# Gated cross-attention and block-quantized GELU feed-forward, each added to the input

A Trainium2 kernel in raw Bass, and a series of changes to it. Each change is traced through the code, then its result is given.

For each batch the kernel normalizes the last rows of `x`, attends from them to `ctx_in` under a causal mask, gives the earlier rows the mean of the values, and adds the gated result to `xt`. A feed-forward then runs over eight row tiles in two groups of four: layer norm, quantization in blocks of 32, `fc`, `ACT.Gelu`, quantization again, `proj`, and a gated add back into `xt`. The quantizers keep the exponent of each block's absolute maximum, add a large constant scaled by it so that the sum rounds to the block's step, and subtract the constant again. Sync and ScalarE issue the loads (Sync also the stores), GpSimd adds the attention residual and forms the norm factors, TensorE does products and transposes, ScalarE activations and PSUM copies, VectorE statistics, quantization and final sums. A prologue covers batch 0's attention and the start of its feed-forward, a `Fori` on each engine overlaps one batch's feed-forward with the next one's attention, and semaphores with counts linear in the batch order the hand-overs inside it.

## The inputs

The reference program's inputs, by name, type and shape:

~~~text
x: float32 [4, 1024, 256]
ctx_1024: float32 [4, 154, 256]
g_xattn: float32 [1]
g_ffn: float32 [1]
L0_xattn_Wq: float32 [256, 256]
L0_xattn_bq: float32 [256]
L0_xattn_Wk: float32 [256, 256]
L0_xattn_bk: float32 [256]
L0_xattn_Wv: float32 [256, 256]
L0_xattn_bv: float32 [256]
L0_xattn_Wo: float32 [256, 256]
L0_xattn_bo: float32 [256]
L0_ffn_w_fc: float32 [1024, 256]
L0_ffn_b_fc: float32 [1024]
L0_ffn_w_proj: float32 [256, 1024]
L0_ffn_b_proj: float32 [256]
~~~

## The kernel

This version passes the check below.

~~~python
from contextlib import ExitStack
import concourse.bass as bass
from concourse import mybir
ALU = mybir.AluOpType
ACT = mybir.ActivationFunctionType
AX = mybir.AxisListType
F32 = mybir.dt.float32
BF16 = mybir.dt.bfloat16
I32 = mybir.dt.int32
P = 128
EXPONENT = 0x7F800000
TINY = 2.0 ** -126
ROUND_BF16 = 24.0
ROUND_F32 = 1.5 * 2.0 ** 20
MASKED = -1.0e11
EPS = 1e-5
def build(nc, x, ctx_in, g_xattn, g_ffn, Wq, bq, Wk, bk, Wv, bv, Wo, bo, w_fc, b_fc, w_proj, b_proj, out):
    B, S, D = x.shape
    CTX = ctx_in.shape[1]
    HID = w_fc.shape[0]
    BLK = 32
    HEADS, DH = 16, 16
    KC = D // P
    XB, HB = D // BLK, HID // BLK
    HC = HID // P
    T = S // P
    GT = 4
    NG = T // GT
    HALF = HID // 2
    HG = HEADS // 4
    VG = 4 * DH
    RB = -(-CTX // 32)
    ROWS = RB * 32
    R1 = CTX - P
    FIRST = S - CTX
    U = P - R1
    assert KC == 2 and NG == 2 and HC == 8 and HG == 4 and FIRST == (T - 2) * P + U
    UNITS = [(rb, list(range(HG))) for rb in range(RB - 1)] + [(RB - 1, [0, 1]), (RB - 1, [2, 3])]
    NU = len(UNITS)
    KEYS = [min(32 * (rb + 1), CTX) for rb, _ in UNITS]
    SCORES = [(rb, par) for rb in range(RB) for par in range(2)]
    NS = len(SCORES)
    BKEYS = [min(32 * (rb + 1), CTX) for rb in range(RB)]
    def prob_at(rb, hg):
        return HG * sum(BKEYS[:rb]) + hg * BKEYS[rb]
    with ExitStack() as stack:
        def sb(name, shape, dt=F32):
            return stack.enter_context(nc.sbuf_tensor(name, shape, dt))
        def ps(name, shape, dt=F32):
            return stack.enter_context(nc.psum_tensor(name, shape, dt))
        def sem(name):
            return stack.enter_context(nc.semaphore(name))
        ident_b = sb("ident_b", [P, P], BF16)
        ident_f = sb("ident_f", [P, P])
        fold = sb("fold", [P, 32])
        head_mask = sb("head_mask", [P, 4])
        query_mask = sb("query_mask", [P, 4])
        causal = sb("causal", [P, 32], BF16)
        first_causal, first_query = sb("first_causal", [P, 32], BF16), sb("first_query", [P, 4])
        inv_ctx = sb("inv_ctx", [P, 1])
        minus_half = sb("minus_half", [P, GT])
        minus_one = sb("minus_one", [P, GT])
        eps = sb("eps", [P, GT])
        ones_b = sb("ones_b", [96, P], BF16)
        wq_sb, wk_sb, wv_sb, wo_sb = (sb(n, [P, KC, D]) for n in ("wq_sb", "wk_sb", "wv_sb", "wo_sb"))
        bq_sb, bk_sb = sb("bq_sb", [P, KC]), sb("bk_sb", [P, KC])
        bv_rows, bo_rows = sb("bv_rows", [P, D]), sb("bo_rows", [P, D])
        gates = sb("gates", [P, 2])
        tanh_g = sb("tanh_g", [P, 2])
        gated_bo = sb("gated_bo", [P, D])
        bias_row = sb("bias_row", [1, HID + D])
        bias_rest = sb("bias_rest", [1, 2, HID + D])
        bias_hi = sb("bias_hi", [1, 2, HID + D], BF16)
        bias3 = sb("bias3", [96, HID + D], BF16)
        wfc_raw = sb("wfc_raw", [P, HC, D])
        wproj_raw = sb("wproj_raw", [P, KC, HID])
        w_amax = sb("w_amax", [P, 2, HC * XB])
        w_exp = sb("w_exp", [P, 2, HC * XB])
        w_magic = sb("w_magic", [P, 2, HC * XB])
        wfcT = sb("wfcT", [P, KC, HID], BF16)
        wprojT = sb("wprojT", [P, HC, D], BF16)
        rows0, rows1 = sb("rows0", [P, D]), sb("rows1", [R1, D])
        ctx0, ctx1 = sb("ctx0", [P, D]), sb("ctx1", [R1, D])
        a_bn = sb("a_bn", [P, 2, 6])
        a_mv = sb("a_mv", [P, 2, 2])
        a_ve = sb("a_ve", [P, 2])
        a_rstd = sb("a_rstd", [P, 2])
        a_mr = sb("a_mr", [P, 2])
        a_shift = sb("a_shift", [P, 2])
        rowsn0, rowsn1 = sb("rowsn0", [P, D]), sb("rowsn1", [R1, D])
        ctxT = sb("ctxT", [P, KC, CTX])
        rowsT = sb("rowsT", [P, KC, ROWS])
        kT = sb("kT", [P, KC, CTX])
        qT = sb("qT", [P, KC, ROWS])
        qdiag = sb("qdiag", [P, KC, RB, 4, 32])
        v0, v1 = sb("v0", [P, HG, VG + 1]), sb("v1", [R1, HG, VG + 1])
        neg_max = sb("neg_max", [P, RB, 2, 2])
        probs = sb("probs", [P, HG * sum(BKEYS)])
        probsT = sb("probsT", [P, 4, P])
        rden = sb("rden", [P, 4])
        mask_rden = sb("mask_rden", [P, 4, 4])
        outs = sb("outs", [P, 4, 4, DH])
        attT = sb("attT", [P, KC, P + ROWS])
        res_mean = sb("res_mean", [P, D])
        res_att = sb("res_att", [P, 2, D])
        xt = sb("xt", [P, NG, GT, D])
        bn = sb("bn", [P, GT, 6])
        mv = sb("mv", [P, GT, 2])
        ve = sb("ve", [P, GT])
        rstd = sb("rstd", [P, GT])
        mr = sb("mr", [P, GT])
        shift = sb("shift", [P, GT])
        xn = sb("xn", [P, GT, D])
        x_amax = sb("x_amax", [P, GT, XB])
        x_exp = sb("x_exp", [P, GT, XB])
        x_magic = sb("x_magic", [P, GT, XB], BF16)
        xq = sb("xq", [P, GT, D], BF16)
        xqT = sb("xqT", [P, GT, KC, P], BF16)
        h = sb("h", [P, 4, HID])
        h_amax = sb("h_amax", [P, 2, HB])
        h_exp = sb("h_exp", [P, 2, HB])
        h_magic = sb("h_magic", [P, 2, HB], BF16)
        hq = sb("hq", [P, 4, HID], BF16)
        hqT = sb("hqT", [P, 2, HC, P], BF16)
        fc_ps = [ps(f"fc_ps{i}", [P, HALF]) for i in range(2)]
        hT_ps = [ps(f"hT_ps{i}", [P, HC, P], BF16) for i in range(2)]
        y_ps = ps("y_ps", [P, 512])
        xT_ps = ps("xT_ps", [P, GT, KC, P], BF16)
        att_a = ps("att_a", [P, 512])
        att_b = ps("att_b", [P, 512])
        score_ps = [att_a, att_b]
        rows_in, ctx_rows_in = sem("rows_in"), sem("ctx_rows_in")
        weights_in, wfc_in, wproj_in, small_in, bias_in = (
            sem(n) for n in ("weights_in", "wfc_in", "wproj_in", "small_in", "bias_in"))
        x_in = [sem(f"x_in{g}") for g in range(NG)]
        stored = [sem(f"stored{g}") for g in range(NG)]
        mask_step, masks_done = sem("mask_step"), sem("masks_done")
        zeroed, const_done, tanh_done, gbo_done = (
            sem(n) for n in ("zeroed", "const_done", "tanh_done", "gbo_done"))
        bias_split, bias3_done = sem("bias_split"), sem("bias3_done")
        w_amax_done, w_exp_done, w_magic_done, w_added, wq_done, wT_tr, wT_sb = (
            sem(n) for n in ("w_amax_done", "w_exp_done", "w_magic_done", "w_added", "wq_done", "wT_tr", "wT_sb"))
        a_bn_done, a_mv_done, a_rstd_step, a_rstd_done, rowsn_done = (
            sem(n) for n in ("a_bn_done", "a_mv_done", "a_rstd_step", "a_rstd_done", "rowsn_done"))
        ctxT_tr, rowsT_tr, ctxT_sb, rowsT_sb, k_mm, q_mm, v_mm, mean_mm, resm_mm = (
            sem(n) for n in ("ctxT_tr", "rowsT_tr", "ctxT_sb", "rowsT_sb", "k_mm", "q_mm", "v_mm", "mean_mm", "resm_mm"))
        kT_sb, qT_sb, q_sb, v_sb, mean_sb, resm_done = (sem(n) for n in ("kT_sb", "qT_sb", "q_sb", "v_sb", "mean_sb", "resm_done"))
        score_mm, max_done, probs_done, pT_tr, pT_sb, pv_mm, rden_done, mrden_done, outs_done, oT_mm, oT_sb = (
            sem(n) for n in ("score_mm", "max_done", "probs_done", "pT_tr", "pT_sb", "pv_mm", "rden_done",
                             "mrden_done", "outs_done", "oT_mm", "oT_sb"))
        resa_mm, resa_done = sem("resa_mm"), sem("resa_done")
        x1_done, bn_done, mv_done, rstd_step, rstd_done, xn_done = (
            sem(n) for n in ("x1_done", "bn_done", "mv_done", "rstd_step", "rstd_done", "xn_done"))
        x_amax_done, x_exp_done, x_magic_done, x_added, xq_done, xT_tr, xT_sb = (
            sem(n) for n in ("x_amax_done", "x_exp_done", "x_magic_done", "x_added", "xq_done", "xT_tr", "xT_sb"))
        fc_mm, gelu_done, h_amax_done, h_exp_done, h_magic_done, h_added, hq_done, hT_tr, hT_sb, y_mm = (
            sem(n) for n in ("fc_mm", "gelu_done", "h_amax_done", "h_exp_done", "h_magic_done", "h_added",
                             "hq_done", "hT_tr", "hT_sb", "y_mm"))
        y_free = sem("y_free")
        x_groups = x.rearrange("b (g n p) d -> (b g) p n d", p=P, g=NG)
        out_groups = out.rearrange("b (g n p) d -> (b g) p n d", p=P, g=NG)
        def group_of(view, b, g):
            return view[bass.ds(NG * b + g, 1), :, :, :].rearrange("o p n d -> (o p) n d")
        def batch_rows(view, b, first, n):
            return view[bass.ds(b, 1), first:first + n, :].rearrange("o s d -> (o s) d")
        block = stack.enter_context(nc.Block())
        @block.sync
        def _(sp):
            def load_attention(b, later):
                if later:
                    sp.wait_ge(rowsn_done, b)
                    sp.wait_ge(ctxT_tr, b)
                sp.dma_start(ctx0[:, :], batch_rows(ctx_in, b, 0, P)).then_inc(ctx_rows_in, 16)
                sp.dma_start(ctx1[:, :], batch_rows(ctx_in, b, P, R1)).then_inc(ctx_rows_in, 16)
                sp.dma_start(rows0[:, :], batch_rows(x, b, FIRST, P)).then_inc(rows_in, 16)
                sp.dma_start(rows1[:, :], batch_rows(x, b, FIRST + P, R1)).then_inc(rows_in, 16)
            def load_x(b, g, later):
                if later:
                    sp.wait_ge(stored[g], 16 * b)
                sp.dma_start(xt[:, g, :, :], group_of(x_groups, b, g)).then_inc(x_in[g], 16)
            def store(b, g):
                sp.wait_ge(y_free, 1 + T * b + GT * (g + 1))
                sp.dma_start(group_of(out_groups, b, g), xt[:, g, :, :]).then_inc(stored[g], 16)
            load_attention(0, False)
            sp.dma_start(wk_sb[:, :, :], Wk.rearrange("(c p) n -> p c n", p=P)).then_inc(weights_in, 16)
            sp.dma_start(wq_sb[:, :, :], Wq.rearrange("(c p) n -> p c n", p=P)).then_inc(weights_in, 16)
            sp.dma_start(wv_sb[:, :, :], Wv.rearrange("(c p) n -> p c n", p=P)).then_inc(weights_in, 16)
            sp.dma_start(wo_sb[:, :, :], Wo.rearrange("(c p) n -> p c n", p=P)).then_inc(weights_in, 16)
            load_x(0, 0, False)
            sp.dma_start(wproj_raw[:, :, :], w_proj.rearrange("(c p) k -> p c k", p=P)).then_inc(wproj_in, 16)
            load_x(0, 1, False)
            with sp.Fori(0, B - 1) as b:
                load_attention(b + 1, True)
                for g in range(NG):
                    store(b, g)
                    load_x(b + 1, g, True)
            for g in range(NG):
                store(B - 1, g)
            for g in range(NG):
                sp.wait_ge(stored[g], 16 * B)
        @block.gpsimd
        def _(pool):
            for a in (ident_b, ident_f, first_causal, bias3):
                nc.gpsimd.memset(a[:, :], 0.0).then_inc(zeroed, 1)
            nc.gpsimd.memset(rowsT[:, :, :], 0.0).then_inc(zeroed, 1)
            nc.gpsimd.memset(a_mv[:, :, :], 0.0).then_inc(zeroed, 1)
            for a, value in ((inv_ctx, 1.0 / CTX), (minus_half, -0.5), (minus_one, -1.0), (eps, EPS), (ones_b, 1.0),
                             (first_query, DH ** -0.5)):
                nc.gpsimd.memset(a[:, :], value).then_inc(zeroed, 1)
            for v in (v0, v1):
                nc.gpsimd.memset(v[:, :, VG:], 1.0).then_inc(zeroed, 1)
            pool.wait_ge(zeroed, 14)
            for a in (ident_b, ident_f):
                nc.gpsimd.affine_select(out=a[:, :], in_=a[:, :], compare_op=ALU.not_equal, fill=1.0, base=0,
                                        pattern=[[-1, P]], channel_multiplier=1).then_inc(const_done, 1)
            nc.gpsimd.affine_select(out=first_causal[:, :], in_=first_causal[:, :], compare_op=ALU.is_ge, fill=MASKED,
                                    base=0, pattern=[[-1, 32]], channel_multiplier=1).then_inc(const_done, 1)
            nc.gpsimd.affine_select(out=first_query[:, :], in_=first_query[:, :], compare_op=ALU.is_ge, fill=0.0,
                                    base=0, pattern=[[-DH, 4]], channel_multiplier=1).then_inc(const_done, 1)
            pool.wait_ge(const_done, 4)
            nc.gpsimd.affine_select(out=first_query[:, :], in_=first_query[:, :], compare_op=ALU.is_ge, fill=0.0,
                                    base=DH - 1, pattern=[[DH, 4]], channel_multiplier=-1).then_inc(const_done, 1)
            def att_rstd(b):
                pool.wait_ge(a_mv_done, 2 * b + 2)
                nc.gpsimd.tensor_tensor(a_ve[:, :], a_mv[:, :, 1], eps[:, 0:2], ALU.add).then_inc(a_rstd_step, 1)
                pool.wait_ge(a_rstd_step, 3 * b + 1)
                nc.gpsimd.tensor_tensor(a_rstd[:, :], a_ve[:, :], minus_half[:, 0:2], ALU.pow).then_inc(a_rstd_step, 1)
                pool.wait_ge(a_rstd_step, 3 * b + 2)
                nc.gpsimd.tensor_tensor(a_mr[:, :], a_mv[:, :, 0], a_rstd[:, :], ALU.mult).then_inc(a_rstd_step, 1)
                pool.wait_ge(a_rstd_step, 3 * b + 3)
                nc.gpsimd.tensor_tensor(a_shift[:, :], a_mr[:, :], minus_one[:, 0:2], ALU.mult).then_inc(a_rstd_done, 1)
            def add_residual(b, g):
                pool.wait_ge(x_in[g], 16 * b + 16)
                if g == 0:
                    pool.wait_ge(resm_done, b + 1)
                    nc.gpsimd.tensor_tensor(xt[:, g, :, :], xt[:, g, :, :],
                                            res_mean[:, None, :].broadcast_to([P, GT, D]), ALU.add)\
                        .then_inc(x1_done, 1)
                else:
                    nc.gpsimd.tensor_tensor(xt[:, g, 0:2, :], xt[:, g, 0:2, :],
                                            res_mean[:, None, :].broadcast_to([P, 2, D]), ALU.add)
                    pool.wait_ge(resa_done, b + 1)
                    nc.gpsimd.tensor_tensor(xt[:, g, 2:4, :], xt[:, g, 2:4, :], res_att[:, :, :], ALU.add)\
                        .then_inc(x1_done, 1)
            def ffn_rstd(b, g):
                n = NG * b + g
                pool.wait_ge(mv_done, n + 1)
                nc.gpsimd.tensor_tensor(ve[:, :], mv[:, :, 1], eps[:, :], ALU.add).then_inc(rstd_step, 1)
                pool.wait_ge(rstd_step, 3 * n + 1)
                nc.gpsimd.tensor_tensor(rstd[:, :], ve[:, :], minus_half[:, :], ALU.pow).then_inc(rstd_step, 1)
                pool.wait_ge(rstd_step, 3 * n + 2)
                nc.gpsimd.tensor_tensor(mr[:, :], mv[:, :, 0], rstd[:, :], ALU.mult).then_inc(rstd_step, 1)
                pool.wait_ge(rstd_step, 3 * n + 3)
                nc.gpsimd.tensor_tensor(shift[:, :], mr[:, :], minus_one[:, :], ALU.mult).then_inc(rstd_done, 1)
            att_rstd(0)
            pool.wait_ge(bias_in, 32)
            nc.gpsimd.tensor_copy(bias_hi[:, 0, :], bias_row[:, :]).then_inc(bias_split, 1)
            pool.wait_ge(bias_split, 1)
            nc.gpsimd.tensor_tensor(bias_rest[:, 0, :], bias_row[:, :], bias_hi[:, 0, :], ALU.subtract)\
                .then_inc(bias_split, 1)
            pool.wait_ge(bias_split, 2)
            nc.gpsimd.tensor_copy(bias_hi[:, 1, :], bias_rest[:, 0, :]).then_inc(bias_split, 1)
            pool.wait_ge(bias_split, 3)
            nc.gpsimd.tensor_tensor(bias_rest[:, 1, :], bias_rest[:, 0, :], bias_hi[:, 1, :], ALU.subtract)\
                .then_inc(bias_split, 1)
            add_residual(0, 0)
            ffn_rstd(0, 0)
            with pool.Fori(0, B - 1) as b:
                add_residual(b, 1)
                ffn_rstd(b, 1)
                att_rstd(b + 1)
                add_residual(b + 1, 0)
                ffn_rstd(b + 1, 0)
            add_residual(B - 1, 1)
            ffn_rstd(B - 1, 1)
        @block.tensor
        def _(pe):
            mm, tr = nc.tensor.matmul, nc.tensor.transpose
            def att_project(b):
                pe.wait_ge(ctx_rows_in, 32 * b + 32)
                if isinstance(b, int) and b == 0:
                    pe.wait_ge(const_done, 2)
                else:
                    pe.wait_ge(resa_done, b)
                for c in range(KC):
                    tr(att_a[:, c * CTX:c * CTX + P], ctx0[:, c * P:(c + 1) * P], ident_f[:, :])
                    i = tr(att_a[:, c * CTX + P:(c + 1) * CTX], ctx1[:, c * P:(c + 1) * P], ident_f[0:R1, 0:R1])
                i.then_inc(ctxT_tr, 1)
                pe.wait_ge(rowsn_done, b + 1)
                for c in range(KC):
                    tr(att_b[:, c * ROWS:c * ROWS + P], rowsn0[:, c * P:(c + 1) * P], ident_f[:, :])
                    i = tr(att_b[:, c * ROWS + P:c * ROWS + CTX], rowsn1[:, c * P:(c + 1) * P], ident_f[0:R1, 0:R1])
                i.then_inc(rowsT_tr, 1)
                pe.wait_ge(ctxT_sb, b + 1)
                if isinstance(b, int) and b == 0:
                    pe.wait_ge(weights_in, 64)
                for c in range(KC):
                    for k in range(KC):
                        i = mm(att_a[:, c * CTX:(c + 1) * CTX], wk_sb[:, k, c * P:(c + 1) * P], ctxT[:, k, :],
                               start=(k == 0), stop=(k == KC - 1))
                i.then_inc(k_mm, 1)
                pe.wait_ge(rowsT_sb, b + 1)
                for c in range(KC):
                    for k in range(KC):
                        i = mm(att_b[:, c * ROWS:(c + 1) * ROWS], wq_sb[:, k, c * P:(c + 1) * P], rowsT[:, k, :],
                               start=(k == 0), stop=(k == KC - 1))
                i.then_inc(q_mm, 1)
                pe.wait_ge(kT_sb, b + 1)
                for k in range(KC):
                    mm(att_a[:, 0:D], ctxT[:, k, 0:P], wv_sb[:, k, :], start=(k == 0), stop=(k == KC - 1))
                for k in range(KC):
                    i = mm(att_a[0:R1, D:2 * D], ctxT[:, k, P:CTX], wv_sb[:, k, :], start=(k == 0),
                           stop=(k == KC - 1))
                i.then_inc(v_mm, 1)
                pe.wait_ge(qT_sb, b + 1)
                pe.wait_ge(v_sb, b + 1)
                for hg in range(HG):
                    mean = att_b[64 * (hg % 2):64 * (hg % 2) + 64, hg // 2:hg // 2 + 1]
                    mm(mean, v0[:, hg, 0:VG], inv_ctx[:, :], start=True, stop=False)
                    i = mm(mean, v1[:, hg, 0:VG], inv_ctx[0:R1, :], start=False, stop=True)
                i.then_inc(mean_mm, 1)
                pe.wait_ge(mean_sb, b + 1)
                for c in range(KC):
                    i = mm(att_a[:, 0:D], attT[:, c, 0:P], wo_sb[:, c, :], start=(c == 0), stop=(c == KC - 1))
                i.then_inc(resm_mm, 1)
            def scores(b, s):
                rb, par = SCORES[s]
                n, keys, bank = NS * b + s, BKEYS[rb], score_ps[par]
                if s == 0:
                    pe.wait_ge(resm_done, b + 1)
                    pe.wait_ge(q_sb, b + 1)
                if s == 1:
                    pe.wait_ge(mean_sb, b + 1)
                if s >= 2:
                    pe.wait_ge(probs_done, n - 1)
                part = slice(64 * par, 64 * par + 64)
                w = keys - 32 * rb
                for i in range(2):
                    mm(bank[:, i * keys:(i + 1) * keys], qdiag[part, i, rb, :, :], kT[part, i, 0:keys],
                       start=True, stop=False)
                    last = mm(bank[:, i * keys + 32 * rb:(i + 1) * keys], ident_b[:, :], causal[:, 0:w],
                              start=False, stop=True)
                last.then_inc(score_mm, 1)
            def turn_probs(b, u):
                rb, gs = UNITS[u]
                n, keys = NU * b + u, KEYS[u]
                if u == 0:
                    pe.wait_ge(probs_done, NS * b + NS)
                else:
                    pe.wait_ge(pT_sb, n)
                for i, hg in enumerate(gs):
                    at = prob_at(rb, hg)
                    turn = mm if i == 0 and keys == 64 else tr
                    last = turn(att_a[0:min(keys, P), i * P:(i + 1) * P], probs[:, at:at + min(keys, P)],
                                ident_f[:, :])
                    if keys > P:
                        last = tr(att_a[0:keys - P, (2 + i) * P:(3 + i) * P], probs[:, at + P:at + keys],
                                  ident_f[:, :])
                last.then_inc(pT_tr, 1)
            def weigh_values(b, u):
                rb, gs = UNITS[u]
                n, keys = NU * b + u, KEYS[u]
                pe.wait_ge(pT_sb, n + 1)
                if u >= 1:
                    pe.wait_ge(oT_sb, n)
                for i, hg in enumerate(gs):
                    k = min(keys, P)
                    last = mm(att_b[:, i * (VG + 1):(i + 1) * (VG + 1)], probsT[0:k, i, :], v0[0:k, hg, :],
                              start=True, stop=(keys <= P))
                    if keys > P:
                        last = mm(att_b[:, i * (VG + 1):(i + 1) * (VG + 1)], probsT[0:keys - P, 2 + i, :],
                                  v1[:, hg, :], start=False, stop=True)
                last.then_inc(pv_mm, 1)
            def turn_outs(b, u):
                rb, gs = UNITS[u]
                pe.wait_ge(outs_done, NU * b + u + 1)
                for i, hg in enumerate(gs):
                    part = slice(64 * (hg % 2), 64 * (hg % 2) + 64)
                    last = mm(att_b[part, 384 + 32 * (hg // 2):416 + 32 * (hg // 2)], outs[:, i, :, :], fold[:, :],
                              start=True, stop=True)
                last.then_inc(oT_mm, 1)
            def project_attention(b):
                pe.wait_ge(oT_sb, NU * b + NU)
                for t in range(2):
                    first = R1 + P * t
                    for c in range(KC):
                        last = mm(att_a[:, t * D:(t + 1) * D], attT[:, c, first:first + P], wo_sb[:, c, :],
                                  start=(c == 0), stop=(c == KC - 1))
                last.then_inc(resa_mm, 1)
            def turn_x(b, g):
                pe.wait_ge(xq_done, NG * b + g + 1)
                for t in range(GT):
                    for c in range(KC):
                        last = tr(xT_ps[:, t, c, :], xq[:, t, c * P:(c + 1) * P], ident_b[:, :])
                last.then_inc(xT_tr, 1)
            def fc(b, t, first):
                n = T * b + t
                if t % GT == 0:
                    pe.wait_ge(xT_sb, NG * b + t // GT + 1)
                for s in range(2):
                    if not (first and t == 0):
                        pe.wait_ge(gelu_done, 2 * n - 1 + s)
                    cols = slice(s * HALF, (s + 1) * HALF)
                    mm(fc_ps[s][:, :], ones_b[:, :], bias3[:, cols], start=True, stop=False)
                    for c in range(KC):
                        last = mm(fc_ps[s][:, :], xqT[:, t % GT, c, :], wfcT[:, c, cols], start=False,
                                  stop=(c == KC - 1))
                    last.then_inc(fc_mm, 1)
            def turn_h(b, t):
                pe.wait_ge(hq_done, T * b + t + 1)
                for c in range(HC):
                    last = tr(hT_ps[t % 2][:, c, :], hq[:, t % 4, c * P:(c + 1) * P], ident_b[:, :])
                last.then_inc(hT_tr, 1)
            def proj(b, t):
                n = T * b + t
                pe.wait_ge(y_free, n + 1)
                mm(y_ps[:, 0:D], ones_b[:, :], bias3[:, HID:HID + D], start=True, stop=False)
                pe.wait_ge(hT_sb, n + 1)
                for c in range(HC):
                    last = mm(y_ps[:, 0:D], hqT[:, t % 2, c, :], wprojT[:, c, :], start=False, stop=(c == HC - 1))
                last.then_inc(y_mm, 1)
            def body(b, more):
                fc(b, 2, False); fc(b, 3, False)
                turn_h(b, 0); turn_h(b, 1); proj(b, 0); proj(b, 1)
                turn_x(b, 1)
                if more:
                    att_project(b + 1)
                fc(b, 4, False); fc(b, 5, False)
                if more:
                    for s in range(NS):
                        scores(b + 1, s)
                turn_h(b, 2); turn_h(b, 3); proj(b, 2); proj(b, 3)
                fc(b, 6, False); fc(b, 7, False)
                if more:
                    for u in range(3):
                        turn_probs(b + 1, u); weigh_values(b + 1, u); turn_outs(b + 1, u)
                turn_h(b, 4); turn_h(b, 5); proj(b, 4); proj(b, 5)
                if more:
                    turn_x(b + 1, 0)
                    fc(b + 1, 0, False); fc(b + 1, 1, False)
                    for u in range(3, NU):
                        turn_probs(b + 1, u); weigh_values(b + 1, u); turn_outs(b + 1, u)
                    project_attention(b + 1)
                turn_h(b, 6); turn_h(b, 7); proj(b, 6); proj(b, 7)
            att_project(0)
            pe.wait_ge(masks_done, 1)
            for s in range(NS):
                scores(0, s)
            for k in range(2):
                pe.wait_ge(wq_done, 1)
                for c in range(HC):
                    last = tr(hT_ps[k][:, c, :], hq[:, c // 4, (c % 4) * D + k * P:(c % 4) * D + (k + 1) * P],
                              ident_b[:, :])
                last.then_inc(wT_tr, 1)
            for k in range(2):
                pe.wait_ge(wq_done, 2)
                pe.wait_ge(wT_sb, k + 1)
                for c in range(HC):
                    last = tr(hT_ps[k][:, c, :], hq[:, 2 + k, c * P:(c + 1) * P], ident_b[:, :])
                last.then_inc(wT_tr, 1)
            turn_x(0, 0)
            pe.wait_ge(bias3_done, 3)
            pe.wait_ge(wT_sb, 4)
            fc(0, 0, True); fc(0, 1, True)
            for u in range(NU):
                turn_probs(0, u); weigh_values(0, u); turn_outs(0, u)
            project_attention(0)
            with pe.Fori(0, B - 1) as b:
                body(b, True)
            body(B - 1, False)
        @block.scalar
        def _(act):
            run = nc.scalar.activation
            def norm_rows(b):
                act.wait_ge(rows_in, 32 * b + 32)
                act.wait_ge(a_rstd_done, b + 1)
                run(rowsn0[:, :], rows0[:, :], ACT.Identity, bias=a_shift[:, 0:1], scale=a_rstd[:, 0:1])
                run(rowsn1[:, :], rows1[:, :], ACT.Identity, bias=a_shift[0:R1, 1:2], scale=a_rstd[0:R1, 1:2])\
                    .then_inc(rowsn_done, 1)
            def copy_ctxT(b):
                act.wait_ge(ctxT_tr, b + 1)
                run(ctxT[:, :, :], att_a[:, 0:KC * CTX], ACT.Copy).then_inc(ctxT_sb, 1)
            def copy_kT(b):
                act.wait_ge(k_mm, b + 1)
                for c in range(KC):
                    last = run(kT[:, c, :], att_a[:, c * CTX:(c + 1) * CTX], ACT.Identity, bias=bk_sb[:, c:c + 1])
                last.then_inc(kT_sb, 1)
            def copy_qT(b):
                act.wait_ge(q_mm, b + 1)
                for c in range(KC):
                    last = run(qT[:, c, :], att_b[:, c * ROWS:(c + 1) * ROWS], ACT.Identity, bias=bq_sb[:, c:c + 1])
                last.then_inc(qT_sb, 1)
            def exp_scores(b, s):
                rb, par = SCORES[s]
                keys = BKEYS[rb]
                act.wait_ge(max_done, NS * b + s + 1)
                for i in range(2):
                    at = prob_at(rb, 2 * i + par)
                    last = run(probs[:, at:at + keys], score_ps[par][:, i * keys:(i + 1) * keys], ACT.Exp,
                               bias=neg_max[:, rb, par, i:i + 1])
                last.then_inc(probs_done, 1)
            def copy_probsT(b, u):
                gs, keys = UNITS[u][1], KEYS[u]
                act.wait_ge(pT_tr, NU * b + u + 1)
                w, k = len(gs) * P, min(keys, P)
                last = run(probsT[0:k, 0:len(gs), :], att_a[0:k, 0:w], ACT.Copy)
                if keys > P:
                    last = run(probsT[0:keys - P, 2:4, :], att_a[0:keys - P, 2 * P:4 * P], ACT.Copy)
                last.then_inc(pT_sb, 1)
            def norm_x(b, g):
                act.wait_ge(rstd_done, NG * b + g + 1)
                for t in range(GT):
                    last = run(xn[:, t, :], xt[:, g, t, :], ACT.Identity, bias=shift[:, t:t + 1],
                               scale=rstd[:, t:t + 1])
                last.then_inc(xn_done, 1)
            def copy_xT(b, g):
                act.wait_ge(xT_tr, NG * b + g + 1)
                run(xqT[:, :, :, :], xT_ps[:, :, :, :], ACT.Copy).then_inc(xT_sb, 1)
            def gelu(b, t):
                n = T * b + t
                for s in range(2):
                    act.wait_ge(fc_mm, 2 * n + s + 1)
                    run(h[:, t % 4, s * HALF:(s + 1) * HALF], fc_ps[s][:, :], ACT.Gelu).then_inc(gelu_done, 1)
            def copy_hT(b, t):
                act.wait_ge(hT_tr, T * b + t + 1)
                run(hqT[:, t % 2, :, :], hT_ps[t % 2][:, :, :], ACT.Copy).then_inc(hT_sb, 1)
            def body(b, more):
                gelu(b, 2); gelu(b, 3)
                copy_hT(b, 0); copy_hT(b, 1)
                norm_x(b, 1)
                copy_xT(b, 1)
                if more:
                    norm_rows(b + 1); copy_ctxT(b + 1); copy_kT(b + 1); copy_qT(b + 1)
                gelu(b, 4); gelu(b, 5)
                if more:
                    for s in range(NS):
                        exp_scores(b + 1, s)
                copy_hT(b, 2); copy_hT(b, 3)
                gelu(b, 6); gelu(b, 7)
                if more:
                    for u in range(3):
                        copy_probsT(b + 1, u)
                copy_hT(b, 4); copy_hT(b, 5)
                if more:
                    norm_x(b + 1, 0)
                    copy_xT(b + 1, 0)
                    gelu(b + 1, 0); gelu(b + 1, 1)
                    for u in range(3, NU):
                        copy_probsT(b + 1, u)
                copy_hT(b, 6); copy_hT(b, 7)
            as_cols = "(c p) -> p c"
            act.dma_start(bk_sb[:, :], bk.rearrange(as_cols, p=P), allow_slow_non_contiguous=True).then_inc(small_in, 16)
            act.dma_start(bq_sb[:, :], bq.rearrange(as_cols, p=P), allow_slow_non_contiguous=True).then_inc(small_in, 16)
            act.dma_start(bv_rows[:, :], bv[None, :].broadcast_to([P, D])).then_inc(small_in, 16)
            act.dma_start(bo_rows[:, :], bo[None, :].broadcast_to([P, D])).then_inc(small_in, 16)
            act.dma_start(gates[:, 0:1], g_xattn[None, :].broadcast_to([P, 1])).then_inc(small_in, 16)
            act.dma_start(gates[:, 1:2], g_ffn[None, :].broadcast_to([P, 1])).then_inc(small_in, 16)
            wfc_rows = w_fc.rearrange("(k c w) d -> w k c d", c=HC, w=4)
            for w in range(4):
                act.dma_start(wfc_raw[32 * w:32 * w + 32, :, :],
                              wfc_rows[w:w + 1, :, :, :].rearrange("o k c d -> (o k) c d")).then_inc(wfc_in, 16)
            act.dma_start(bias_row[:, 0:HID], b_fc[None, :]).then_inc(bias_in, 16)
            act.dma_start(bias_row[:, HID:HID + D], b_proj[None, :]).then_inc(bias_in, 16)
            copy_ctxT(0)
            norm_rows(0)
            act.wait_ge(small_in, 96)
            copy_kT(0); copy_qT(0)
            run(tanh_g[:, :], gates[:, :], ACT.Tanh).then_inc(tanh_done, 1)
            for s in range(NS):
                exp_scores(0, s)
            act.wait_ge(zeroed, 14)
            for r, (need, part) in enumerate(((1, bias_hi[:, 0, :]), (3, bias_hi[:, 1, :]), (4, bias_rest[:, 1, :]))):
                act.wait_ge(bias_split, need)
                run(bias3[32 * r:32 * r + 1, 0:HID].rearrange("a (w k) -> a w k", k=HB),
                    part[:, 0:HID].rearrange("a (k w) -> a w k", w=BLK), ACT.Copy)
                run(bias3[32 * r:32 * r + 1, HID:HID + D], part[:, HID:HID + D], ACT.Copy).then_inc(bias3_done, 1)
            for k in range(2):
                act.wait_ge(wT_tr, k + 1)
                run(wfcT[:, k, :], hT_ps[k][:, :, :], ACT.Copy).then_inc(wT_sb, 1)
            for k in range(2):
                act.wait_ge(wT_tr, k + 3)
                run(wprojT[:, :, k * P:(k + 1) * P], hT_ps[k][:, :, :], ACT.Copy).then_inc(wT_sb, 1)
            norm_x(0, 0)
            copy_xT(0, 0)
            gelu(0, 0); gelu(0, 1)
            for u in range(NU):
                copy_probsT(0, u)
            with act.Fori(0, B - 1) as b:
                body(b, True)
            body(B - 1, False)
        @block.vector
        def _(dve):
            tt, ts, red = nc.vector.tensor_tensor, nc.vector.tensor_scalar, nc.vector.tensor_reduce
            def att_stats(b):
                dve.wait_ge(rows_in, 32 * b + 32)
                nc.vector.bn_stats(a_bn[:, 0, :], rows0[:, :]).then_inc(a_bn_done, 1)
                nc.vector.bn_stats(a_bn[0:R1, 1, :], rows1[:, :]).then_inc(a_bn_done, 1)
                dve.drain()
                nc.vector.bn_aggr(a_mv[:, 0, :], a_bn[:, 0, :]).then_inc(a_mv_done, 1)
                nc.vector.bn_aggr(a_mv[0:R1, 1, :], a_bn[0:R1, 1, :]).then_inc(a_mv_done, 1)
            def copy_rowsT(b):
                dve.wait_ge(rowsT_tr, b + 1)
                nc.vector.tensor_copy(rowsT[:, :, 0:CTX],
                                      att_b[:, 0:KC * ROWS].rearrange("p (c r) -> p c r", c=KC)[:, :, 0:CTX])\
                    .then_inc(rowsT_sb, 1)
            def spread_q(b):
                dve.wait_ge(qT_sb, b + 1)
                for c in range(KC):
                    q = qT[:, c, :].rearrange("p (o n r) -> p o n r", o=1, r=32)
                    last = tt(qdiag[:, c, :, :, :].rearrange("p n j r -> p j n r"), q.broadcast_to([P, 4, RB, 32]),
                              query_mask[:, :, None, None].broadcast_to([P, 4, RB, 32]), ALU.mult)
                last.then_inc(q_sb, 1)
            def copy_v(b):
                dve.wait_ge(v_mm, b + 1)
                tt(v0[:, :, 0:VG], att_a[:, 0:D].rearrange("p (g n) -> p g n", g=HG),
                   bv_rows[:, :].rearrange("p (g n) -> p g n", g=HG), ALU.add)
                tt(v1[:, :, 0:VG], att_a[0:R1, D:2 * D].rearrange("p (g n) -> p g n", g=HG),
                   bv_rows[0:R1, :].rearrange("p (g n) -> p g n", g=HG), ALU.add).then_inc(v_sb, 1)
            def spread_mean(b):
                dve.wait_ge(mean_mm, b + 1)
                nc.vector.tensor_copy(attT[:, :, 0:P], att_b[:, 0:KC, None].broadcast_to([P, KC, P]))\
                    .then_inc(mean_sb, 1)
            def mean_residual(b, later):
                dve.wait_ge(resm_mm, b + 1)
                if later:
                    dve.wait_ge(x1_done, NG * b)
                nc.vector.scalar_tensor_tensor(out=res_mean[:, :], in0=att_a[:, 0:D], scalar=tanh_g[:, 0:1],
                                               in1=gated_bo[:, :], op0=ALU.mult, op1=ALU.add).then_inc(resm_done, 1)
            def max_scores(b, s):
                rb, par = SCORES[s]
                keys = BKEYS[rb]
                dve.wait_ge(score_mm, NS * b + s + 1)
                red(neg_max[:, rb, par, :], score_ps[par][:, 0:2 * keys].rearrange("p (g k) -> p g k", k=keys),
                    AX.X, ALU.max, negate=True).then_inc(max_done, 1)
            def weigh_outs(b, u):
                gs = len(UNITS[u][1])
                n = NU * b + u
                dve.wait_ge(pv_mm, n + 1)
                pv = att_b[:, 0:gs * (VG + 1)].rearrange("p (g n) -> p g n", g=gs)
                nc.vector.reciprocal(rden[:, 0:gs], pv[:, :, VG]).then_inc(rden_done, 1)
                dve.wait_ge(rden_done, n + 1)
                tt(mask_rden[:, 0:gs, :], head_mask[:, None, :].broadcast_to([P, gs, 4]),
                   rden[:, 0:gs, None].broadcast_to([P, gs, 4]), ALU.mult).then_inc(mrden_done, 1)
                dve.wait_ge(mrden_done, n + 1)
                tt(outs[:, 0:gs, :, :], pv[:, :, 0:VG].rearrange("p g (j d) -> p g j d", j=4),
                   mask_rden[:, 0:gs, :, None].broadcast_to([P, gs, 4, DH]), ALU.mult).then_inc(outs_done, 1)
            def copy_oT(b, u):
                rb, gs = UNITS[u]
                w = KEYS[u] - 32 * rb
                dve.wait_ge(oT_mm, NU * b + u + 1)
                c0, c1 = gs[0] // 2, gs[-1] // 2 + 1
                src = att_b[:, 384:448].rearrange("p (c r) -> p c r", c=KC)
                nc.vector.tensor_copy(attT[:, c0:c1, P + 32 * rb:P + 32 * rb + w], src[:, c0:c1, 0:w])\
                    .then_inc(oT_sb, 1)
            def att_residual(b):
                dve.wait_ge(resa_mm, b + 1)
                nc.vector.scalar_tensor_tensor(out=res_att[:, :, :], in0=att_a[:, :].rearrange("p (t d) -> p t d", t=2),
                                               scalar=tanh_g[:, 0:1],
                                               in1=gated_bo[:, None, :].broadcast_to([P, 2, D]),
                                               op0=ALU.mult, op1=ALU.add).then_inc(resa_done, 1)
            def stats_x(b, g):
                n = NG * b + g
                dve.wait_ge(x1_done, n + 1)
                for t in range(GT):
                    nc.vector.bn_stats(bn[:, t, :], xt[:, g, t, :]).then_inc(bn_done, 1)
                dve.drain()
                for t in range(GT):
                    last = nc.vector.bn_aggr(mv[:, t, :], bn[:, t, :])
                last.then_inc(mv_done, 1)
            def quant_x(b, g):
                n = NG * b + g
                dve.wait_ge(xn_done, n + 1)
                red(x_amax[:, :, :], xn[:, :, :].rearrange("p t (k w) -> p t k w", w=BLK), AX.X, ALU.max,
                    apply_absolute_value=True).then_inc(x_amax_done, 1)
                dve.wait_ge(x_amax_done, n + 1)
                ts(x_exp[:, :, :].bitcast(I32), x_amax[:, :, :].bitcast(I32), EXPONENT, None, ALU.bitwise_and)\
                    .then_inc(x_exp_done, 1)
                dve.wait_ge(x_exp_done, n + 1)
                ts(x_magic[:, :, :], x_exp[:, :, :], TINY, ROUND_BF16, ALU.max, ALU.mult).then_inc(x_magic_done, 1)
                dve.wait_ge(x_magic_done, n + 1)
                magic = x_magic[:, :, None, :].broadcast_to([P, GT, BLK, XB])
                xqv = xq[:, :, :].rearrange("p t (w k) -> p t w k", k=XB)
                tt(xqv, xn[:, :, :].rearrange("p t (k w) -> p t w k", w=BLK), magic, ALU.add).then_inc(x_added, 1)
                dve.wait_ge(x_added, n + 1)
                tt(xqv, xqv, magic, ALU.subtract).then_inc(xq_done, 1)
            def quant_h(b, j):
                for t in (2 * j, 2 * j + 1):
                    dve.wait_ge(gelu_done, 2 * (T * b + t) + 2)
                    red(h_amax[:, t % 2, :], h[:, t % 4, :].rearrange("p (w k) -> p k w", k=HB), AX.X, ALU.max,
                        apply_absolute_value=True).then_inc(h_amax_done, 1)
                n = T // 2 * b + j
                dve.wait_ge(h_amax_done, 2 * n + 2)
                ts(h_exp[:, :, :].bitcast(I32), h_amax[:, :, :].bitcast(I32), EXPONENT, None, ALU.bitwise_and)\
                    .then_inc(h_exp_done, 1)
                dve.wait_ge(h_exp_done, n + 1)
                ts(h_magic[:, :, :], h_exp[:, :, :], TINY, ROUND_BF16, ALU.max, ALU.mult).then_inc(h_magic_done, 1)
                dve.wait_ge(h_magic_done, n + 1)
                views = []
                for t in (2 * j, 2 * j + 1):
                    hv = h[:, t % 4, :].rearrange("p (w k) -> p w k", k=HB)
                    qv = hq[:, t % 4, :].rearrange("p (w k) -> p w k", k=HB)
                    magic = h_magic[:, t % 2, None, :].broadcast_to([P, BLK, HB])
                    views.append((qv, magic))
                    tt(qv, hv, magic, ALU.add).then_inc(h_added, 1)
                for i, (qv, magic) in enumerate(views):
                    dve.wait_ge(h_added, 2 * n + i + 1)
                    tt(qv, qv, magic, ALU.subtract).then_inc(hq_done, 1)
            def add_y(b, t):
                dve.wait_ge(y_mm, T * b + t + 1)
                nc.vector.scalar_tensor_tensor(out=xt[:, t // GT, t % GT, :], in0=y_ps[:, 0:D], scalar=tanh_g[:, 1:2],
                                               in1=xt[:, t // GT, t % GT, :], op0=ALU.mult, op1=ALU.add)\
                    .then_inc(y_free, 1)
            def body(b, more):
                quant_h(b, 0)
                stats_x(b, 1)
                add_y(b, 0); add_y(b, 1)
                quant_x(b, 1)
                if more:
                    att_stats(b + 1); copy_rowsT(b + 1); spread_q(b + 1); copy_v(b + 1)
                    spread_mean(b + 1); mean_residual(b + 1, True)
                quant_h(b, 1)
                if more:
                    for s in range(NS):
                        max_scores(b + 1, s)
                add_y(b, 2); add_y(b, 3)
                quant_h(b, 2)
                if more:
                    stats_x(b + 1, 0)
                    for u in range(3):
                        weigh_outs(b + 1, u); copy_oT(b + 1, u)
                add_y(b, 4); add_y(b, 5)
                if more:
                    quant_x(b + 1, 0)
                quant_h(b, 3)
                if more:
                    for u in range(3, NU):
                        weigh_outs(b + 1, u); copy_oT(b + 1, u)
                    att_residual(b + 1)
                add_y(b, 6); add_y(b, 7)
            dve.sem_inc(y_free, 1)
            dve.wait_ge(zeroed, 14)
            att_stats(0)
            nc.vector.memset(head_mask[:, :], 0.0).then_inc(mask_step, 1)
            dve.wait_ge(mask_step, 1)
            dve.wait_ge(const_done, 5)
            for q in range(4):
                part = slice(32 * q, 32 * q + 32)
                nc.vector.memset(head_mask[part, q:q + 1], 1.0)
                nc.vector.tensor_copy(fold[part, :], ident_f[part, part])
                nc.vector.tensor_copy(causal[part, :], first_causal[0:32, :])
            for a in range(2):
                last = nc.vector.tensor_copy(query_mask[64 * a:64 * a + 64, :], first_query[0:64, :])
            last.then_inc(masks_done, 1)
            copy_rowsT(0)
            dve.wait_ge(small_in, 96)
            spread_q(0); copy_v(0); spread_mean(0)
            dve.wait_ge(tanh_done, 1)
            ts(gated_bo[:, :], bo_rows[:, :], tanh_g[:, 0:1], None, ALU.mult).then_inc(gbo_done, 1)
            dve.wait_ge(gbo_done, 1)
            mean_residual(0, False)
            for s in range(NS):
                max_scores(0, s)
            raw = (wfc_raw[:, :, :].rearrange("p c (k w) -> p c k w", w=BLK),
                   wproj_raw[:, :, :].rearrange("p c (k w) -> p c k w", w=BLK))
            for i, loaded in enumerate(((wfc_in, 64), (wproj_in, 16))):
                dve.wait_ge(*loaded)
                n, k = (HC, XB) if i == 0 else (KC, HB)
                red(w_amax[:, i, :].rearrange("p (c k) -> p c k", k=k), raw[i], AX.X, ALU.max,
                    apply_absolute_value=True).then_inc(w_amax_done, 1)
                dve.wait_ge(w_amax_done, i + 1)
                ts(w_exp[:, i, :].bitcast(I32), w_amax[:, i, :].bitcast(I32), EXPONENT, None, ALU.bitwise_and)\
                    .then_inc(w_exp_done, 1)
                dve.wait_ge(w_exp_done, i + 1)
                ts(w_magic[:, i, :], w_exp[:, i, :], TINY, ROUND_F32, ALU.max, ALU.mult).then_inc(w_magic_done, 1)
                dve.wait_ge(w_magic_done, i + 1)
                magic = w_magic[:, i, :].rearrange("p (c o k) -> p c o k", c=n, o=1).broadcast_to([P, n, BLK, k])
                summed = h[:, 2 * i:2 * i + 2, :].rearrange("p a f -> p (a f)").rearrange("p (c w k) -> p c w k", c=n, k=k)
                quant = hq[:, 2 * i:2 * i + 2, :].rearrange("p a f -> p (a f)").rearrange("p (c w k) -> p c w k", c=n, k=k)
                tt(summed, raw[i].rearrange("p c k w -> p c w k"), magic, ALU.add).then_inc(w_added, 1)
                dve.wait_ge(w_added, i + 1)
                tt(quant, summed, magic, ALU.subtract).then_inc(wq_done, 1)
            stats_x(0, 0)
            quant_x(0, 0)
            for u in range(NU):
                weigh_outs(0, u); copy_oT(0, u)
            att_residual(0)
            with dve.Fori(0, B - 1) as b:
                body(b, True)
            body(B - 1, False)
_INS = ["x", "ctx_1024", "g_xattn", "g_ffn", "L0_xattn_Wq", "L0_xattn_bq", "L0_xattn_Wk", "L0_xattn_bk",
        "L0_xattn_Wv", "L0_xattn_bv", "L0_xattn_Wo", "L0_xattn_bo", "L0_ffn_w_fc", "L0_ffn_b_fc",
        "L0_ffn_w_proj", "L0_ffn_b_proj"]
def kernel(**inputs):
    import numpy as np
    from concourse import bacc
    from concourse.bass_utils import run_bass_kernel_spmd
    nc = bacc.Bacc("TRN2", target_bir_lowering=False, num_devices=1)
    arrays, args = {}, []
    for name in _INS:
        a = np.ascontiguousarray(inputs[name])
        arrays[f"in_{name}"] = a
        args.append(nc.dram_tensor(f"in_{name}", a.shape, mybir.dt.from_np(a.dtype), kind="ExternalInput").ap())
    x = inputs["x"]
    args.append(nc.dram_tensor("out_0", x.shape, mybir.dt.from_np(x.dtype), kind="ExternalOutput").ap())
    build(nc, *args)
    return run_bass_kernel_spmd(nc, [arrays], core_ids=[0]).results[0]["out_0"]
~~~

## The check

Each version is built for the chip and then run in the instruction-level simulator with its race detector on. The run must end, and the outputs must be finite and agree with the reference within bounds. A version can fail by a data race (a PSUM bank conflict among them), a semaphore race, a deadlock, NaN or inf, wrong values, a read of memory that it has not written, or a refusal by the build. The simulator fills memory that was never written with NaN and refuses most reads of bytes that still belong to an earlier tile.

## Change 1, to the kernel above

~~~diff
--- before.py
+++ after.py
@@ -10,7 +10,6 @@
 P = 128
 EXPONENT = 0x7F800000
 TINY = 2.0 ** -126
-ROUND_BF16 = 24.0
 ROUND_F32 = 1.5 * 2.0 ** 20
 MASKED = -1.0e11
 EPS = 1e-5
@@ -119,7 +118,7 @@
         h = sb("h", [P, 4, HID])
         h_amax = sb("h_amax", [P, 2, HB])
         h_exp = sb("h_exp", [P, 2, HB])
-        h_magic = sb("h_magic", [P, 2, HB], BF16)
+        h_magic = sb("h_magic", [P, 2, HB])
         hq = sb("hq", [P, 4, HID], BF16)
         hqT = sb("hqT", [P, 2, HC, P], BF16)
         fc_ps = [ps(f"fc_ps{i}", [P, HALF]) for i in range(2)]
@@ -676,13 +675,14 @@
                 ts(x_exp[:, :, :].bitcast(I32), x_amax[:, :, :].bitcast(I32), EXPONENT, None, ALU.bitwise_and)\
                     .then_inc(x_exp_done, 1)
                 dve.wait_ge(x_exp_done, n + 1)
-                ts(x_magic[:, :, :], x_exp[:, :, :], TINY, ROUND_BF16, ALU.max, ALU.mult).then_inc(x_magic_done, 1)
+                ts(x_magic[:, :, :], x_exp[:, :, :], TINY, ROUND_F32, ALU.max, ALU.mult).then_inc(x_magic_done, 1)
                 dve.wait_ge(x_magic_done, n + 1)
                 magic = x_magic[:, :, None, :].broadcast_to([P, GT, BLK, XB])
                 xqv = xq[:, :, :].rearrange("p t (w k) -> p t w k", k=XB)
-                tt(xqv, xn[:, :, :].rearrange("p t (k w) -> p t w k", w=BLK), magic, ALU.add).then_inc(x_added, 1)
+                xnv = xn[:, :, :].rearrange("p t (k w) -> p t w k", w=BLK)
+                tt(xnv, xnv, magic, ALU.add).then_inc(x_added, 1)
                 dve.wait_ge(x_added, n + 1)
-                tt(xqv, xqv, magic, ALU.subtract).then_inc(xq_done, 1)
+                tt(xqv, xnv, magic, ALU.subtract).then_inc(xq_done, 1)
             def quant_h(b, j):
                 for t in (2 * j, 2 * j + 1):
                     dve.wait_ge(gelu_done, 2 * (T * b + t) + 2)
@@ -693,18 +693,18 @@
                 ts(h_exp[:, :, :].bitcast(I32), h_amax[:, :, :].bitcast(I32), EXPONENT, None, ALU.bitwise_and)\
                     .then_inc(h_exp_done, 1)
                 dve.wait_ge(h_exp_done, n + 1)
-                ts(h_magic[:, :, :], h_exp[:, :, :], TINY, ROUND_BF16, ALU.max, ALU.mult).then_inc(h_magic_done, 1)
+                ts(h_magic[:, :, :], h_exp[:, :, :], TINY, ROUND_F32, ALU.max, ALU.mult).then_inc(h_magic_done, 1)
                 dve.wait_ge(h_magic_done, n + 1)
                 views = []
                 for t in (2 * j, 2 * j + 1):
                     hv = h[:, t % 4, :].rearrange("p (w k) -> p w k", k=HB)
                     qv = hq[:, t % 4, :].rearrange("p (w k) -> p w k", k=HB)
                     magic = h_magic[:, t % 2, None, :].broadcast_to([P, BLK, HB])
-                    views.append((qv, magic))
-                    tt(qv, hv, magic, ALU.add).then_inc(h_added, 1)
-                for i, (qv, magic) in enumerate(views):
+                    views.append((qv, hv, magic))
+                    tt(hv, hv, magic, ALU.add).then_inc(h_added, 1)
+                for i, (qv, hv, magic) in enumerate(views):
                     dve.wait_ge(h_added, 2 * n + i + 1)
-                    tt(qv, qv, magic, ALU.subtract).then_inc(hq_done, 1)
+                    tt(qv, hv, magic, ALU.subtract).then_inc(hq_done, 1)
             def add_y(b, t):
                 dve.wait_ge(y_mm, T * b + t + 1)
                 nc.vector.scalar_tensor_tensor(out=xt[:, t // GT, t % GT, :], in0=y_ps[:, 0:D], scalar=tanh_g[:, 1:2],
~~~

Both activation quantizers now take `ROUND_F32` as their rounding constant, add it in place in `xn` and `h`, and write `xq` and `hq` only in the subtract; `h_magic` becomes fp32. Two things are to be checked: whether every value stored in `x_magic`, still BF16, is exact, and whether `gelu` and `norm_x` refill `h` and `xn` only after the subtract has read them.

`x_exp` is `x_amax` masked with `EXPONENT`, so after the `ALU.max` with `TINY` it is a power of two, 2^e. Times `ROUND_F32` it is 1.5·2^(e+20), which has two significant bits; BF16 keeps eight and has fp32's exponent range, so `x_magic` is exact. Elements lie below 2^(e+1), so the fp32 sum stays in the binade of 2^(e+20), where the spacing is 2^(e-3). That is also the BF16 spacing around 24·2^e. The subtract returns at most 16 such steps, exact in `xq`.

Each subtract in `quant_h` adds one to `hq_done`, and `turn_h` waits for `T * b + t + 1`. TensorE runs `turn_h(b, 0); turn_h(b, 1)` before `fc(b, 4, False)`, whose `fc_mm` releases the `gelu` into slot 0; tiles 2 and 3 precede 6 and 7, 4 and 5 precede the next batch's 0 and 1, and 6 and 7 precede its 2 and 3.

For `xn`, ScalarE passes `copy_xT` of one group before `norm_x` of the next. That `copy_xT` waits on `xT_tr`, and `turn_x` waits on `xq_done`, the subtract's own increment. Neither buffer is refilled early.

Verdict: it passes the check.

Result: the version passed the check.

## Change 2, on top of change 1

This one passes the check and is taken as given; a later change starts from it.

~~~diff
--- before.py
+++ after.py
@@ -112,7 +112,7 @@
         xn = sb("xn", [P, GT, D])
         x_amax = sb("x_amax", [P, GT, XB])
         x_exp = sb("x_exp", [P, GT, XB])
-        x_magic = sb("x_magic", [P, GT, XB], BF16)
+        x_magic = sb("x_magic", [P, GT, XB])
         xq = sb("xq", [P, GT, D], BF16)
         xqT = sb("xqT", [P, GT, KC, P], BF16)
         h = sb("h", [P, 4, HID])
~~~

## Change 3, to the kernel above

~~~diff
--- before.py
+++ after.py
@@ -693,7 +693,7 @@
                 ts(h_exp[:, :, :].bitcast(I32), h_amax[:, :, :].bitcast(I32), EXPONENT, None, ALU.bitwise_and)\
                     .then_inc(h_exp_done, 1)
                 dve.wait_ge(h_exp_done, n + 1)
-                ts(h_magic[:, :, :], h_exp[:, :, :], TINY, ROUND_BF16, ALU.max, ALU.mult).then_inc(h_magic_done, 1)
+                ts(h_magic[:, :, :], h_exp[:, :, :], TINY, ROUND_F32, ALU.max, ALU.mult).then_inc(h_magic_done, 1)
                 dve.wait_ge(h_magic_done, n + 1)
                 views = []
                 for t in (2 * j, 2 * j + 1):
~~~

In `quant_h`, the factor that scales `h_exp` into `h_magic` becomes `ROUND_F32` in place of `ROUND_BF16`, with the tiles and the add and subtract unchanged. Two things are to be checked: whether `h_magic`, a BF16 tile, holds the scaled constant exactly, and whether the sum written to `hq` keeps the bits of `h` that the subtract is to return.

`h_exp` is `h_amax` masked with `EXPONENT`: a power of two, 2^e, kept at 2^-126 or above by `TINY`. Times `ROUND_F32` it becomes 1.5·2^(e+20), two significant bits within BF16's eight and within its exponent range. `h_magic` therefore holds the constant exactly.

`tt(qv, hv, magic, ALU.add)` writes to `qv`, a view of `hq`, which is declared BF16. Every `h` in the block is below 2^(e+1) in magnitude. The sum lies in the binade of 2^(e+20), where BF16 with seven fraction bits has a spacing of 2^(e+13). Half a spacing is 2^(e+12), far above 2^(e+1), so each sum is stored as the constant itself and no bit of `h` survives.

`tt(qv, qv, magic, ALU.subtract)` then yields zero for every element of every tile. `turn_h` transposes zeros into `hT_ps`, `copy_hT` carries them to `hqT`, and `proj` accumulates nothing onto the `bias3` rows. `add_y` adds only the gated `b_proj` to `xt`, so the whole feed-forward product is missing from the output.

Verdict: it gives wrong values.

Result: the version gave wrong values.

~~~text
output 0 (4, 1024, 256): relative error 5.512e-01 (under 2e-2 is asked for); farthest at (0, 440, 56): -0.7115232944488525 for 2.9121499061584473
~~~

## Change 4, on top of change 2

~~~diff
--- before.py
+++ after.py
@@ -10,6 +10,7 @@
 P = 128
 EXPONENT = 0x7F800000
 TINY = 2.0 ** -126
+ROUND_BF16 = 24.0
 ROUND_F32 = 1.5 * 2.0 ** 20
 MASKED = -1.0e11
 EPS = 1e-5
@@ -118,7 +119,7 @@
         h = sb("h", [P, 4, HID])
         h_amax = sb("h_amax", [P, 2, HB])
         h_exp = sb("h_exp", [P, 2, HB])
-        h_magic = sb("h_magic", [P, 2, HB])
+        h_magic = sb("h_magic", [P, 2, HB], BF16)
         hq = sb("hq", [P, 4, HID], BF16)
         hqT = sb("hqT", [P, 2, HC, P], BF16)
         fc_ps = [ps(f"fc_ps{i}", [P, HALF]) for i in range(2)]
~~~

The tile `h_magic` is allocated as BF16 instead of fp32, and the constant `ROUND_BF16` is defined again without being used. Two things are to be checked: whether `ROUND_F32` times each power of two in `h_exp` is exact in BF16, and whether the sum that the subtract reads is still held in fp32 in `h`.

`h_exp` keeps only exponent bits of `h_amax`, so it is a power of two, 2^e, or zero, and `ALU.max` with `TINY` lifts zero to 2^-126. `ROUND_F32` is 1.5·2^20, and the product 1.5·2^(e+20) needs two significant bits. BF16 has eight, and its exponent field is as wide as fp32's. The narrower `h_magic` stores the same number as the fp32 tile did, and both instructions of a tile read it through one `magic` view.

The sum is written by `tt(hv, hv, magic, ALU.add)`, and `hv` is a view of `h`, declared `sb("h", [P, 4, HID])` with the default F32. With `h` below 2^(e+1), the sum stays in the binade of 2^(e+20), whose fp32 spacing is 2^(e-3): this store does the rounding to the block's step.

After the wait on `h_added`, `tt(qv, hv, magic, ALU.subtract)` reads that fp32 sum and returns at most 16 steps, five significant bits, exact in `hq`. `ROUND_BF16` enters no instruction, so the quantized values are unchanged.

Verdict: it passes the check.

Result: the version passed the check.

## Change 5, on top of change 1

~~~diff
--- before.py
+++ after.py
@@ -10,6 +10,7 @@
 P = 128
 EXPONENT = 0x7F800000
 TINY = 2.0 ** -126
+ROUND_BF16 = 24.0
 ROUND_F32 = 1.5 * 2.0 ** 20
 MASKED = -1.0e11
 EPS = 1e-5
@@ -675,7 +676,7 @@
                 ts(x_exp[:, :, :].bitcast(I32), x_amax[:, :, :].bitcast(I32), EXPONENT, None, ALU.bitwise_and)\
                     .then_inc(x_exp_done, 1)
                 dve.wait_ge(x_exp_done, n + 1)
-                ts(x_magic[:, :, :], x_exp[:, :, :], TINY, ROUND_F32, ALU.max, ALU.mult).then_inc(x_magic_done, 1)
+                ts(x_magic[:, :, :], x_exp[:, :, :], TINY, ROUND_BF16, ALU.max, ALU.mult).then_inc(x_magic_done, 1)
                 dve.wait_ge(x_magic_done, n + 1)
                 magic = x_magic[:, :, None, :].broadcast_to([P, GT, BLK, XB])
                 xqv = xq[:, :, :].rearrange("p t (w k) -> p t w k", k=XB)
~~~

In `quant_x`, the factor that scales `x_exp` into `x_magic` becomes `ROUND_BF16`, whose definition returns, while the sum stays in `xn` and `quant_h` keeps `ROUND_F32`. Two things are to be checked: whether `x_magic`, a BF16 tile, holds the scaled constant exactly, and whether adding it in `xn` rounds each element to the step of its block that the reference uses.

`x_exp`, after the `ALU.max` with `TINY`, is a power of two, 2^e, and `ROUND_BF16` is 24, that is 1.5·2^4. The constant 1.5·2^(e+4) has two significant bits, so the BF16 tile `x_magic` holds it exactly.

`tt(xnv, xnv, magic, ALU.add)` stores the sum in `xn`, an fp32 tile. The sum of 24·2^e and an element below 2^(e+1) lies in the binade of 2^(e+4). With 23 fraction bits the spacing there is 2^(e-19). The step that 24 yields in a BF16 store, and that `ROUND_F32` yields in fp32 for the weights, is 2^(e-3). The add therefore rounds 2^16 times too finely.

The subtract returns nearly the original element, and the store to `xq` trims it only to eight significant bits of its own. `xn` has unit variance; a block whose maximum lies between 2 and 4 has a reference step of 0.25 and an rms rounding of 0.25/√12, about 0.07. `xq` lacks that rounding, so `fc` works on inputs about 7 percent off in such blocks, and the feed-forward output disagrees with the reference.

Verdict: it gives wrong values.

Result: the version gave wrong values.

~~~text
output 0 (4, 1024, 256): relative error 6.195e-02 (under 2e-2 is asked for); farthest at (0, 532, 145): -0.6924781799316406 for -1.1105766296386719
~~~

## Change 6, to the kernel above

~~~diff
--- before.py
+++ after.py
@@ -676,7 +676,7 @@
                 ts(x_exp[:, :, :].bitcast(I32), x_amax[:, :, :].bitcast(I32), EXPONENT, None, ALU.bitwise_and)\
                     .then_inc(x_exp_done, 1)
                 dve.wait_ge(x_exp_done, n + 1)
-                ts(x_magic[:, :, :], x_exp[:, :, :], TINY, ROUND_BF16, ALU.max, ALU.mult).then_inc(x_magic_done, 1)
+                ts(x_magic[:, :, :], x_exp[:, :, :], TINY, ROUND_F32, ALU.max, ALU.mult).then_inc(x_magic_done, 1)
                 dve.wait_ge(x_magic_done, n + 1)
                 magic = x_magic[:, :, None, :].broadcast_to([P, GT, BLK, XB])
                 xqv = xq[:, :, :].rearrange("p t (w k) -> p t w k", k=XB)
~~~

In `quant_x`, the factor that scales `x_exp` into `x_magic` becomes `ROUND_F32` in place of `ROUND_BF16`, with the tiles and the add and subtract unchanged. Two things are to be checked: whether the sum written to `xq` keeps the bits of `xn` that the subtract is to return, and whether `x_magic`, a BF16 tile, holds the scaled constant exactly.

`xq` is declared BF16, and `tt(xqv, xn[:, :, :].rearrange("p t (k w) -> p t w k", w=BLK), magic, ALU.add)` stores the sum there. `magic` is now 1.5·2^(e+20), where 2^e is the exponent of the block's maximum, so every element is below 2^(e+1). In the binade of 2^(e+20), seven fraction bits give a spacing of 2^(e+13). An element is smaller than half of that, 2^(e+12), by a factor of at least 2^11. Each stored sum is the constant alone, and `tt(xqv, xqv, magic, ALU.subtract)` returns zero everywhere.

The constant has two significant bits, and BF16 keeps eight with fp32's exponent range, so `x_magic` holds it exactly. The scaling is right; the elements vanish in the store of the sum.

`turn_x` then transposes zeros into `xT_ps`, and `copy_xT` fills `xqT` with them. `fc` leaves only `b_fc`, summed from the rows of `bias3`, in `fc_ps`, the same for all tokens. Every row receives one identical feed-forward result that does not depend on `xn`.

Verdict: it gives wrong values.

Result: the version gave wrong values.

~~~text
output 0 (4, 1024, 256): relative error 5.493e-01 (under 2e-2 is asked for); farthest at (0, 440, 56): -0.6953297257423401 for 2.9121499061584473
~~~
